# A change to a kernel

A Trainium2 kernel in raw Bass. Each change is traced through the code before it is run; then its result is given, and at the end why.

## The inputs

From the reference program:

~~~python
kernel_name = 'mk_decoder_preln_d1_seqx_r8_0eb1ec'
~~~

The reference program's inputs, by name, type and shape:

~~~text
x: float32 [32, 56, 128]
ctx_1024: float32 [32, 1500, 128]
L0_attn_W_ih: float32 [80, 128]
L0_attn_W_hh: float32 [80, 20]
L0_attn_b_ih: float32 [80]
L0_attn_b_hh: float32 [80]
L0_attn_W_mu: float32 [3, 20]
L0_attn_b_mu: float32 [3]
L0_attn_W_sig: float32 [1, 20]
L0_attn_b_sig: float32 [1]
L0_xattn_WQ: float32 [128, 1024]
L0_xattn_WK: float32 [128, 1024]
L0_xattn_WV: float32 [128, 1024]
L0_xattn_WO: float32 [1024, 128]
L0_xattn_bO: float32 [128]
L0_ffn_W_router: float32 [128, 4]
L0_ffn_W1: float32 [4, 128, 512]
L0_ffn_b1: float32 [4, 512]
L0_ffn_Wo: float32 [512, 128]
L0_ffn_bo: float32 [128]
L0_ffn_ln_gamma: float32 [128]
L0_ffn_ln_beta: float32 [128]
~~~

## The kernel

This version passes the check below. Parts that the changes do not touch are left out, as marked.

~~~python
from contextlib import ExitStack
import concourse.bass as bass
from concourse import mybir
F32 = mybir.dt.float32
F32R = mybir.dt.float32r
I32 = mybir.dt.int32
ALU = mybir.AluOpType
ACT = mybir.ActivationFunctionType
AX = mybir.AxisListType
def decoder_layer(nc, x, ctx_1024, W_ih, W_hh, b_ih, b_hh, W_mu, b_mu, W_sig, b_sig,
                  WQ, WK, WV, WO, bO, W_router, W1, b1, Wo, bo, ln_gamma, ln_beta, out):
    B, S, D = x.shape
# ... lines 13 to 32 left out
    GROUPS = PAIRS // G4
# ... lines 34 to 39 left out
    with ExitStack() as stack:
        def sb(name, shape, dt=F32):
            return stack.enter_context(nc.sbuf_tensor(name, shape, dt))
        ps = stack.enter_context(nc.psum_tensor("ps", [128, 8, 512], F32))
# ... lines 44 to 99 left out
        W = PAIRS * TOK
        gauss_d = cut(W, TOK).rearrange("p (k i) -> p k i", k=PAIRS)
        gauss_w = cut(W, TOK).rearrange("p (k i) -> p k i", k=PAIRS)
# ... lines 103 to 127 left out
        rel = cut(TOK, TOK)
        causal = cut(TOK, TOK)
# ... lines 130 to 144 left out
        seen = sb("seen", [TOK, PAIRS])
        best = sb("best", [TOK, PAIRS])
        logits = sb("logits", [TOK, PAIRS, E])
        is_best = sb("is_best", [TOK, PAIRS, E])
        onehot = sb("onehot", [TOK, PAIRS * E])
        onehot_k = onehot[:].rearrange("p (k e) -> p k e", e=E)
        rows_b = sb("rows_b", [TOK, 2, D])
        y_sb = ctx_raw[0][0:TOK, 0:2 * G4 * D].rearrange("p (n k d) -> p n k d", n=2, k=G4)
        o_sb = ctx_raw[1][0:TOK, 0:2 * G4 * D].rearrange("p (n k d) -> p n k d", n=2, k=G4)
        w1_hi = [ctxT_hi[e // 2][:, e % 2 * FF:(e % 2 + 1) * FF] for e in range(E)]
        w1_lo = [ctxT_lo[e // 2][:, e % 2 * FF:(e % 2 + 1) * FF] for e in range(E)]
        b1_r = sb("b1_r", [128, 2, FF], F32R)
        onehotT = [sb(f"onehotT{q}", [128, GT], F32R)[:] for q in range(GROUPS)]
        xT_halves = x_halves[:].rearrange("p (n t) -> p n t", n=2)
        expert_x = [t[:].rearrange("p (n t) -> p n t", n=2) for t in (*q_hi, *q_lo)]
        s = {name: stack.enter_context(nc.semaphore("s_" + name)) for name in (
            "x_in lstm_w_in attn_w_in ffn_w_in ctx_in0 ctx_in1 nat_in0 nat_in1 out_stored0 out_stored1 "
            "identity_made ones_made minus_made indices_made rel_made causal_made picks_made zeros_made "
# ... lines 163 to 169 stand in the diff
            "ident_r_made scored maxed copied run_turned max_found spread_ps subbed prob_done "
            "prob_added weighted u_act u_dve sums_ps recip_done projected head_added x2_done "
            "pick_e_made pick_e_sb rows_ps rows_copied logit_ps logits_read onehot_step onehot_made onehotT_ps onehotT_sb "
            "w1_hi_done w1_lo_done pads_zeroed b1_hi_done b1_lo_done xT_hi_done xT_lo_done mask_ps masked expert_used hid_ps hid_act "
            "yT_ps yT_sb y_ps y_step y_var y_pow beta_added out_made"
        ).split()}
        def need(eng, name, value):
            if not isinstance(value, int) or value > 0:
                eng.wait_ge(s[name], value)
        PLACES = (".... .... .... .... .... .... t.p. t.p. t.p. ..p. .... ....",
                  ".... .... .... .... .... .... t... t.q. t.q. q.qs sss. ....")
        LAST_PLACES = {(PAIRS - 2, 1): ".... .... .... .... .... .... t.x. t.x. t.l. l.xs lsss ....",
                       (PAIRS - 1, 0): ".... .... .... .... .... .... p.p. p.p. .... .... ooo. ....",
                       (PAIRS - 1, 1): ".... .... .... .... .... .... .... .... .... .... ..k. ..k."}
        PIECES = {"k": "mask", "x": "tokens", "l": "logits", "o": "onehot", "t": "turn", "s": "sums", "p": "project", "q": "query"}
        EARLY = 4
        SUBS_AT = {1: (4, 5), 2: (6,), 3: (7, 8), 4: (9,), 5: (10, 11)}
        EXPS_AT = {0: (2, 3), **SUBS_AT}
# ... lines 188 to 204 left out
        def bank_read(what, which, i, k):
            nb = 2 * i + k + 1
            return {"turn": ("ctxT_lo_done", MP * (nb + 1) + which + 1), "sums": ("recip_done", 4 * i + which + 1),
                    "project": ("head_added", H * (i - 1) + 4 * (which + 1)), "query": ("q_staged", 4 * (i + 2) + which + 1),
                    "tokens": ("xT_sb", 2 * GROUPS + which + 1), "logits": ("logits_read", which + 1),
# ... lines 210 to 215 left out
            before = {SIDE + n: ("subbed", STEPS * (2 * i + k + 1)) for n in range(2)}
            rows = []
            for place, what, which, bank in side_work(i, k):
                rows.append((place, what, which, bank, before[bank]))
                before[bank] = bank_read(what, which, i, k)
            return rows
        def slot_work(i, k, j, places=range(4)):
            return [(what, which, bank) for (slot, place), what, which, bank in side_work(i, k) if slot == j and place in places]
        def sequence(eng, period):
            for k in range(2):
                period(0, k)
            with eng.Fori(1, PAIRS - 2) as i:
                for k in range(2):
                    period(i, k)
            for i in (PAIRS - 2, PAIRS - 1):
                for k in range(2):
                    period(i, k)
        Y_STEPS, Y_READ = 4, 3
# ... lines 234 to 240 stand in the diff
        def _(sp):
            sp.dma_start(resid_k, x.rearrange("b s d -> (b s) d").rearrange("(k p) d -> p k d", p=TOK)).then_inc(s["x_in"], 16)
            sp.dma_start(w_in[0:4 * PE, :], W_ih).then_inc(s["lstm_w_in"], 16)
            sp.dma_start(w_hh_in[0:4 * PE, 0:PE], W_hh).then_inc(s["lstm_w_in"], 16)
            sp.dma_start(w_head_in[0:NB, 0:PE], W_mu).then_inc(s["lstm_w_in"], 16)
            sp.dma_start(w_head_in[NB:NB + 1, 0:PE], W_sig).then_inc(s["lstm_w_in"], 16)
            for column, bias in ((PE, b_ih), (PE + 1, b_hh)):
                sp.dma_start(w_hh_in[0:4 * PE, column:column + 1], bias.rearrange("(n a) -> n a", a=1)).then_inc(s["lstm_w_in"], 16)
            sp.dma_start(w_head_in[0:NB, PE:PE + 1], b_mu.rearrange("(n a) -> n a", a=1)).then_inc(s["lstm_w_in"], 16)
            sp.dma_start(w_head_in[NB:NB + 1, PE:PE + 1], b_sig.rearrange("(n a) -> n a", a=1)).then_inc(s["lstm_w_in"], 16)
            sp.dma_start(wq_raw, WQ).then_inc(s["attn_w_in"], 16)
            sp.dma_start(wk_raw, WK).then_inc(s["attn_w_in"], 16)
            sp.dma_start(wv_raw, WV).then_inc(s["attn_w_in"], 16)
            sp.dma_start(wo_raw[:], WO.rearrange("(c p) n -> p c n", p=128)).then_inc(s["attn_w_in"], 16)
            sp.dma_start(bO_row[:], bO.rearrange("(a n) -> a n", a=1)).then_inc(s["attn_w_in"], 16)
            sp.dma_start(ctx_in[0], ctx_1024[0].rearrange("(p c) d -> p c d", p=CR)).then_inc(s["ctx_in0"], 16)
            for n in range(2):
                sp.dma_start(ctx_nat[n][:], ctx_1024[n].rearrange("(p c) d -> p c d", p=CR)).then_inc(s[f"nat_in{n}"], 16)
# ... lines 259 to 286 left out
        def _(pool):
# ... lines 288 to 300 left out
            def power(count, q):
                tiles = slice(G4 * q, G4 * q + G4)
                pool.wait_ge(s["ln_var"], GROUPS * (count - 1) + q + 1)
                g.tensor_tensor(rstd[:, tiles], veps[:, tiles], minus_half[:, tiles], ALU.pow).then_inc(s["rstd_done"], 1)
            pool.wait_ge(s["minus_made"], 1)
            for q in range(GROUPS):
                power(1, q)
# ... lines 308 to 314 left out
            causal_v = causal.rearrange("p (b i) -> p b i", b=2)
            g.memset(causal, 1.0).then_inc(s["causal_made"], 1)
            pool.wait_ge(s["causal_made"], 1)
            g.affine_select(out=causal_v, in_=causal_v, compare_op=ALU.is_ge, fill=0.0, base=0,
                            pattern=[[-S, 2], [-1, S]], channel_multiplier=1).then_inc(s["causal_made"], 1)
            pool.wait_ge(s["causal_made"], 2)
            g.affine_select(out=causal_v, in_=causal_v, compare_op=ALU.is_ge, fill=0.0, base=S - 1,
                            pattern=[[S, 2], [0, S]], channel_multiplier=-1).then_inc(s["causal_made"], 1)
            g.memset(pick_b, 1.0).then_inc(s["picks_made"], 1)
            g.memset(pick_k, 0.0).then_inc(s["picks_made"], 1)
            pool.wait_ge(s["picks_made"], 2)
            g.affine_select(out=pick_b, in_=pick_b, compare_op=ALU.is_ge, fill=0.0, base=0,
                            pattern=[[-PAIRS, 2], [0, S]], channel_multiplier=1).then_inc(s["picks_made"], 1)
            g.affine_select(out=pick_k, in_=pick_k, compare_op=ALU.not_equal, fill=1.0, base=0,
                            pattern=[[-1, PAIRS]], channel_multiplier=1).then_inc(s["picks_made"], 1)
            pool.wait_ge(s["picks_made"], 4)
            g.affine_select(out=pick_b, in_=pick_b, compare_op=ALU.is_ge, fill=0.0, base=PAIRS - 1,
                            pattern=[[PAIRS, 2], [0, S]], channel_multiplier=-1).then_inc(s["picks_made"], 1)
            g.affine_select(out=pick_k, in_=pick_k, compare_op=ALU.not_equal, fill=1.0, base=-PAIRS,
                            pattern=[[-1, PAIRS]], channel_multiplier=1).then_inc(s["picks_made"], 1)
            g.memset(pick_e_in, 0.0).then_inc(s["pick_e_made"], 1)
# ... lines 336 to 347 stand in the diff
                chunk = [kept(k, j).rearrange("p a (h q) -> p (a h) q", h=HB) for j in range(CH)]
                for j in range(1, CH):
                    need(pool, "prob_done", step_count(b, j))
                    if j == 1:
                        need(pool, "sums_ps", 4 * i)
                    else:
                        need(pool, "prob_added", (CH - 1) * b + j - 1)
                    g.tensor_tensor(summed, chunk[0] if j == 1 else summed, chunk[j], ALU.add).then_inc(s["prob_added"], 1)
                if isinstance(i, int) and i == 0:
                    tiles = slice(k * PAIRS // 2, (k + 1) * PAIRS // 2)
                    if k == 0:
                        need(pool, "ln_done", 2 * GROUPS)
                    g.tensor_tensor(resid_k[:, tiles, :], resid_k[:, tiles, :], bO_b[:, None, :].to_broadcast((TOK, PAIRS // 2, D)), ALU.add).then_inc(s["bO_added"], 1)
                if isinstance(i, int) and i == PAIRS - 2 and k == 0:
                    for q in range(GROUPS - 1):
                        power(3, q)
            sequence(pool, period)
            power(3, GROUPS - 1)
            pool.wait_ge(s["rows_copied"], 1)
            pool.wait_ge(s["ln_done"], 3 * GROUPS)
            for n in range(GROUPS):
                tiles = resid_k[:, G4 * n:G4 * n + G4, :]
                g.tensor_tensor(tiles, tiles, rows_b[:, 1, None, :].to_broadcast((TOK, G4, D)), ALU.add).then_inc(s["beta_added"], 1)
            for n in range(GROUPS):
                tiles = slice(G4 * n, G4 * n + G4)
                pool.wait_ge(s["y_var"], n + 1)
                g.tensor_tensor(rstd[:, tiles], veps[:, tiles], minus_half[:, 0:G4], ALU.pow).then_inc(s["y_pow"], 1)
        @block.tensor
        def _(pe):
# ... lines 377 to 382 left out
            def turn_tokens(banks, count, q):
                pe.wait_ge(s["ln_done"], GROUPS * (count - 1) + q + 1)
                for t in range(G4):
                    m = tr(ps[:, banks[q], t * TOK:(t + 1) * TOK], xnorm[:, G4 * q + t, :], ident[0:TOK, 0:TOK])
                m.then_inc(s["xT_ps"], 1)
            for q in range(GROUPS):
                turn_tokens(TOKEN_BANKS[0], 1, q)
            GATE = (0, 1, 3, 2)
            xT_steps = xT[:].rearrange("d k (b t) -> d t b k", b=2)
            pe.wait_ge(s["xT_sb"], 4)
# ... lines 393 to 399 left out
            def lstm_steps(it, beside=None):
                first, last = isinstance(it, int) and it == 0, isinstance(it, int) and it == ITERS - 1
                for u in range(U8):
# ... lines 403 to 411 left out
                    elif not first:
# ... lines 413 to 415 left out
                    elif not last:
# ... lines 417 to 436 left out
            def router_logits(q, bank):
                if q == 0:
                    pe.wait_ge(s["ffn_w_in"], 16 * 7)
                pe.wait_ge(s["xT_sb"], 2 * GROUPS + q + 1)
# ... lines 441 to 478 left out
            def side(what, which, bank, i, k):
                if what == "turn":
                    turn(i, k, which, bank)
                elif what == "sums":
                    sums(i, which, bank)
                elif what == "project":
                    project(i - 1, which, bank)
                elif what == "query":
                    query(i + 2, which, bank)
                elif what == "tokens":
                    turn_tokens((bank,) * GROUPS, 3, which)
                elif what == "logits":
                    router_logits(which, bank)
                elif what == "onehot":
                    turn_onehot(which, bank)
                elif what == "mask":
# ... lines 495 to 499 left out
            def beside_last(u):
                if u == 0:
                    fold(H // 2 - 1)
                elif u >= 2:
                    need(pe, "ctxT_lo_done", u - 3)
                    turn(-1, (u - 2) // MP, (u - 2) % MP, SIDE + u % 2)
            for gate in range(4):
                input_part(0, gate, 0)
            lstm_steps(0, beside_first)
            with pe.Fori(1, ITERS - 1) as it:
                lstm_steps(it)
            lstm_steps(ITERS - 1, beside_last)
            need(pe, "h_ready", S)
            head(ITERS - 1, U8 - 1).then_inc(s["head_ready"], 1)
            def keep_busy(count, bank):
                for n in range(count):
                    mm(ps[:, bank, 0:WARM], ident[:], qk_w[:, 0:WARM // D, :].rearrange("p h d -> p (h d)"), start=True, stop=True)
            need(pe, "folded_sb", H)
            need(pe, "ctxT_lo_done", 2 * MP - 1)
            keep_busy(4, SIDE)
            pe.wait_ge(s["rows_picked"], 1)
            pe.wait_ge(s["picks_made"], 6)
            mm(ps[0:TOK, 3, 0:PAIRS], mu_l.rearrange("p b j -> p (b j)"), pick_k, start=True, stop=True)
            mm(ps[0:TOK, 3, PAIRS:2 * PAIRS], inv_l.rearrange("p b j -> p (b j)"), pick_k, start=True, stop=True)
# ... lines 524 to 530 stand in the diff
            def self_attention(q):
                pe.wait_ge(s["gaussT_sb"], q + 1)
                for t in range(G4):
                    m = mm(ps[0:TOK, SELF_BANK[q], t * D:(t + 1) * D], gauss_wT[:, G4 * q + t, :], xnorm[:, G4 * q + t, :], start=True, stop=True)
                m.then_inc(s["self_attn_ps"], 1)
            for q in range(GROUPS + 1):
                if q < GROUPS:
                    turn_gauss(q)
                if q:
                    self_attention(q - 1)
            keep_busy(5, SIDE)
            turn_tokens(TOKEN_BANKS[1], 2, 0)
            pe.wait_ge(s["xT_sb"], GROUPS + 1)
            for u in range(4):
                need(pe, "ctxT_lo_done", 2 * MP)
# ... lines 546 to 554 stand in the diff
                        need(pe, "q_lo_done", b + 1)
                        need(pe, "ctxT_lo_done", MP * (b + 1))
                    need(pe, "copied", CH * b + j - 1)
                    need(pe, "maxed", (CH - 1) * (b - 1) + CH - 2 + j if j < 2 else (CH - 1) * b + j - 2)
                rows, cols = slice(j * CR, (j + 1) * CR), slice(half * HALF, (half + 1) * HALF)
                for n, (cx, q) in enumerate(((ctxT_hi, q_hi), (ctxT_hi, q_lo), (ctxT_lo, q_hi))):
                    m = mm(score_ps[j % 2][:, half, :], cx[k][:, rows], q[k][:, cols], start=(n == 0), stop=(n == 2))
                if half == 1:
                    m.then_inc(s["scored"], 1)
            def turn_max(i, k, half):
                b = 2 * i + k
                if half == 0:
                    need(pe, "maxed", (CH - 1) * (b + 1))
                if isinstance(b, int) and b == 0:
                    need(pe, "q_staged", 8)
                else:
                    need(pe, *last_reads(*((i, 0) if k else (i - 1, 1)))[SIDE + half])
                for n in range(4):
                    m = tr(ps[0:QB, SIDE + half, n * CR:(n + 1) * CR], run_max[:, half, n * QB:(n + 1) * QB], ident[0:CR, 0:CR])
# ... lines 574 to 577 left out
                    r = 4 * half + n
                    m = mm(ps[0:CR, SIDE + half, n * QB:(n + 1) * QB], max_all[:, r:r + 1].to_broadcast((QB, CR)), ident_r[:], start=True, stop=True)
                m.then_inc(s["spread_ps"], 1)
            def weigh(i, b, k, j, half):
                if half == 0:
                    if j == 0:
                        need(pe, "u_act", b)
                        need(pe, "u_dve", b)
                        need(pe, f"nat_in{k}", 16 * (i + 1))
                if half == 0 or j == 0:
                    need(pe, "prob_done", step_count(b, j, half))
                m = mm(usum_ps[:, half, :], ctx_nat[k][:, j, :], kept(k, j)[:, half, :], start=(j == 0), stop=(j == CH - 1))
                if half == 1:
                    m.then_inc(s["weighted"], 1)
            for j in range(CH):
                for half in range(2):
                    scores(0, 0, j, half)
                if 4 <= j < 8:
# ... lines 596 to 601 stand in the diff
                last = isinstance(i, int) and i == PAIRS - 1 and k == 1
                work = {(j, p): row for (j, p), *row in side_banks(i, k)}
                def beside(j, p):
                    if (j, p) in work:
                        what, which, bank, (name, value) = work[j, p]
                        need(pe, name, value)
                        side(what, which, bank, i, k)
                for half in range(2):
                    turn_max(i, k, half)
                if not last:
                    for half in range(2):
                        scores(b + 1, 1 - k, 0, half)
                for half in range(2):
                    spread_max(b, half)
                if not last:
                    for half in range(2):
                        scores(b + 1, 1 - k, 1, half)
                for j in range(CH):
# ... lines 620 to 627 left out
            def hidden(n, e):
# ... lines 629 to 631 left out
                for m_ in range(MB):
# ... lines 633 to 642 left out
                    elif m_ == MB - 1:
                        m.then_inc(s["expert_used"], 1)
            def output(n):
                if n == 0:
                    pe.wait_ge(s["xT_sb"], 3 * GROUPS)
# ... lines 648 to 677 left out
            def last_tokens():
                turn_tokens((YT_BANK,) * GROUPS, 3, GROUPS - 1)
# ... lines 680 to 701 left out
        def _(act):
            a = nc.scalar.activation
            def copy_tokens(banks, count, q):
                need(act, "xT_ps", GROUPS * (count - 1) + q + 1)
                a(xT[:, G4 * q:G4 * q + G4, :].rearrange("d k t -> d (k t)"), ps[:, banks[q], 0:GT], ACT.Copy).then_inc(s["xT_sb"], 1)
# ... lines 707 to 710 left out
            for start, stop, half in ((0, 2 * PE, 0.5), (2 * PE, 3 * PE, 1.0), (3 * PE, 4 * PE, 0.5)):
                a(wihT[:, start:stop], ps[:, 3, start:stop], ACT.Copy, scale=half).then_inc(s["lstm_w_sb"], 1)
                a(whhT[0:PE + 2, start:stop], ps[0:PE + 2, 3, 128 + start:128 + stop], ACT.Copy, scale=half / 2).then_inc(s["lstm_w_sb"], 1)
            a(headT[0:PE + 1, :], ps[0:PE + 1, 3, 256:256 + NB + 1], ACT.Copy, scale=0.5).then_inc(s["lstm_w_sb"], 1)
            for q in range(GROUPS):
                copy_tokens(TOKEN_BANKS[0], 1, q)
            def lstm_steps(it, beside=None):
                for u in range(U8):
# ... lines 719 to 723 left out
                    a(cell_t, cell, ACT.Tanh, scale=0.5).then_inc(s["tanhc_ready"], 1)
# ... lines 725 to 742 left out
            def beside_last(u):
                if u == 1:
                    fold_out(H // 2 - 1)
                elif u >= 2:
                    turned_hi(-1, (u - 2) // MP, (u - 2) % MP, SIDE + u % 2)
            lstm_steps(0, beside_first)
            act.wait_ge(s["pick_e_made"], 2)
            a(pick_e[:], pick_e_in, ACT.Copy).then_inc(s["pick_e_sb"], 1)
            act.wait_ge(s["identity_made"], 2)
            a(ident_r[:], ident[0:QB, 0:QB], ACT.Copy).then_inc(s["ident_r_made"], 1)
            with act.Fori(1, ITERS - 1) as it:
                lstm_steps(it)
            lstm_steps(ITERS - 1, beside_last)
            act.wait_ge(s["head_read"], 1)
            a(sig, ps[0:B, 2, 0:S * (NB + 1)].rearrange("p (t n) -> p t n", n=NB + 1)[:, :, NB], ACT.Sigmoid).then_inc(s["sigma_done"], 1)
            def tiles(q):
                return slice(G4 * q, G4 * q + G4)
            def gauss_square(q):
                act.wait_ge(s["gauss_diff"], q + 1)
                a(gauss_w[:, tiles(q), :], gauss_d[:, tiles(q), :], ACT.Square).then_inc(s["gauss_sq"], 1)
            def gauss_exponential(q):
# ... lines 764 to 783 stand in the diff
                a(q_stage[:, :, 4 * which:4 * which + 4, :], ps[:, bank, 0:4 * TOK].rearrange("p (h b q) -> p b h q", h=4, b=2),
                  ACT.Copy).then_inc(s["q_staged"], 1)
            def query_hi(pair, k):
                need(act, "q_staged", 4 * (pair + 1))
                need(act, "scored", CH * (2 * (pair - 1) + k + 1))
                a(q_hi[k][:].rearrange("p (h q) -> p h q", h=H), q_stage[:, k], ACT.Copy).then_inc(s["q_hi_done"], 1)
            def keep_scores(b, k, j):
                need(act, "scored", CH * b + j + 1)
                need(act, "maxed", (CH - 1) * b + j if j else 0)
                before = b - 1 if j else b - 2
                need(act, "weighted", CH * before + j + 1)
                need(act, "prob_added", (CH - 1) * before + max(j, 1))
                a(kept(k, j), score_ps[j % 2], ACT.Copy).then_inc(s["copied"], 1)
            def exponential(b, k, j):
                for part in ((slice(0, 1), slice(1, 2)) if j == 0 else (slice(0, 2),)):
                    need(act, "subbed", step_count(b, j, part.stop - 1))
                    a(kept(k, j)[:, part], kept(k, j)[:, part], ACT.Exp, scale=SCALE).then_inc(s["prob_done"], 1)
            copy_tokens(TOKEN_BANKS[1], 2, 0)
# ... lines 802 to 812 stand in the diff
                need(act, "weighted", CH * (2 * i + k))
                if k == 1:
                    need(act, "projected", 4 * i)
                a(u_sum[:, 0:HB, 1 - k, :], usum_ps[:, 0, :].rearrange("p (h q) -> p h q", h=HB), ACT.Copy).then_inc(s["u_act"], 1)
            def expert_hi(e):
                need(act, "scored", CH * (B - 1 + e // 2))
                a(w1_hi[e], w1_sb[:, e, :], ACT.Copy).then_inc(s["w1_hi_done"], 1)
            def group_halves(n):
                if n == 0:
                    need(act, "weighted", CH * (B - 1) + 1)
                    need(act, "prob_added", (CH - 1) * (B - 1) + 1)
                need(act, "masked", E * n)
                a(xT_halves[:, 0, :], xT[:, G4 * n:G4 * n + G4, :].rearrange("d k t -> d (k t)"), ACT.Copy).then_inc(s["xT_hi_done"], 1)
            def copy_onehot(q, bank):
                need(act, "onehotT_ps", q + 1)
                a(onehotT[q][0:E], ps[0:E, bank, 0:GT], ACT.Copy).then_inc(s["onehotT_sb"], 1)
            def zero_pads():
                for n in range(2):
                    a(b1_r[:, n, :].rearrange("p (m c) -> p m c", m=MB), ident[:, None, :].to_broadcast((128, MB, 128)), ACT.Copy, scale=0.0).then_inc(s["pads_zeroed"], 1)
                for q in range(GROUPS):
                    a(onehotT[q].rearrange("p (m c) -> p m c", m=G4), ident[:, None, 0:TOK].to_broadcast((128, G4, TOK)), ACT.Copy, scale=0.0).then_inc(s["pads_zeroed"], 1)
                act.wait_ge(s["pads_zeroed"], 2 + GROUPS)
            def side_copies(i, k, j, places):
                for what, which, bank in slot_work(i, k, j, places):
                    if what == "turn":
                        turned_hi(i, k, which, bank)
                    elif what == "query":
                        stage_query(i + 2, which, bank)
                    elif what == "tokens":
                        copy_tokens((bank,) * GROUPS, 3, which)
                    elif what == "onehot":
# ... lines 844 to 885 left out
            copy_tokens((YT_BANK,) * GROUPS, 3, GROUPS - 1)
# ... lines 887 to 893 left out
        def _(dve):
# ... lines 895 to 900 left out
            def moments(count, q):
                group = range(G4 * q, G4 * q + G4)
                for t in group:
                    m = v.bn_stats(stats[:, t, :], resid_k[:, t, :])
                norm_step(m)
                for t in group:
                    m = v.bn_aggr(meanvar[:, t, :], stats[:, t, :])
                norm_step(m)
                v.tensor_scalar(veps[:, G4 * q:G4 * q + G4], meanvar[:, G4 * q:G4 * q + G4, 1], 1e-5, None, ALU.add).then_inc(s["ln_var"], 1)
            def scale(count, q):
                dve.wait_ge(s["rstd_done"], GROUPS * (count - 1) + q + 1)
                for t in range(G4 * q, G4 * q + G4):
                    m = v.tensor_scalar(xnorm[:, t, :], resid_k[:, t, :], meanvar[:, t, 0:1], rstd[:, t:t + 1], ALU.subtract, ALU.mult)
                m.then_inc(s["ln_done"], 1)
            def layer_norm(count, before=None):
                for q in range(GROUPS):
                    if before:
                        before(q)
                    moments(count, q)
                    if q:
                        scale(count, q - 1)
                scale(count, GROUPS - 1)
            dve.wait_ge(s["x_in"], 16)
            layer_norm(1)
            gauss_count = [0]
            def then(m):
                gauss_count[0] += 1
                m.then_inc(s["gauss_step"], 1)
                dve.wait_ge(s["gauss_step"], gauss_count[0])
            dve.wait_ge(s["indices_made"], 3)
            v.tensor_copy(jp1, jp1_int)
            v.tensor_copy(i_idx, idx_int)
            then(v.tensor_copy(pos[:, 0:1], p_int))
            dve.wait_ge(s["rel_made"], 2)
# ... lines 935 to 940 stand in the diff
                part = slice(which * MC, (which + 1) * MC)
                need(dve, "ctxT_hi_done", MP * tb + which + 1)
                v.tensor_tensor(ctxT_lo[k][:, part], ps[:, bank, 0:MC], ctxT_hi[k][:, part].bitcast(F32), ALU.subtract).then_inc(s["ctxT_lo_done"], 1)
            def lstm_steps(it, beside=None):
                for u in range(U8):
                    t = U8 * it + u
                    need(dve, "cell_step", 2 * t)
                    need(dve, "tanhg_ready", t + 1)
                    v.scalar_tensor_tensor(cell_parts, gate_act[:, 0:2, :], 1.0, gate_act[:, 3:5, :], ALU.add, ALU.mult).then_inc(s["cell_step"], 1)
                    need(dve, "cell_step", 2 * t + 1)
                    v.scalar_tensor_tensor(cell, cell_parts[:, 1, :], 0.5, cell_parts[:, 0, :], ALU.mult, ALU.add).then_inc(s["cell_step"], 1)
                    need(dve, "tanhc_ready", t + 1)
                    v.scalar_tensor_tensor(lstm_h[0:PE, u, :], gate_act[:, 2, :], 1.0, cell_t, ALU.add, ALU.mult).then_inc(s["h_ready"], 1)
                    if beside:
                        beside(u)
            def beside_last(u):
                if u >= 3:
                    turned_lo(-1, (u - 3) // MP, (u - 3) % MP, SIDE + (u - 1) % 2)
# ... lines 959 to 966 left out
            then(v.scalar_tensor_tensor(mu_t, mu_w[:, 2, :], 1.0 / S, jp1, ALU.mult, ALU.mult))
            then(v.scalar_tensor_tensor(mu_b, mu_w[:, 1, :], 1.0 / S, mu_t, ALU.mult, ALU.add))
            then(v.tensor_tensor_scan(mu, mu_w[:, 0, :], mu_b, 0.0, ALU.mult, ALU.add))
            def over_b(ap):
                return ap[:, None, :].to_broadcast((B, 2, S))
            dve.wait_ge(s["sigma_done"], 1)
            dve.wait_ge(s["picks_made"], 6)
            v.tensor_tensor(mu_l, over_b(mu), pick_b, ALU.mult)
            then(v.scalar_tensor_tensor(sig2, sig, 2.0, sig, ALU.mult, ALU.mult))
            then(v.reciprocal(inv2s, sig2))
            v.tensor_tensor(inv_l, over_b(inv2s), pick_b, ALU.mult).then_inc(s["rows_picked"], 1)
            turned_lo(-1, 1, MP - 1, SIDE + 1)
            dve.wait_ge(s["pick_ps"], 1)
            v.tensor_copy(bO_b[:], ps[0:TOK, 3, 128:128 + D]).then_inc(s["picks_read"], 1)
            then(v.tensor_copy(mu_tok.rearrange("p a k -> p (a k)"), ps[0:TOK, 3, 0:2 * PAIRS]))
            def tiles(q):
                return slice(G4 * q, G4 * q + G4)
            def over_k(ap):
                return ap[:, None, :].to_broadcast((TOK, G4, TOK))
            def over_i(ap, q):
                return ap[:, tiles(q), None].to_broadcast((TOK, G4, TOK))
            def gauss_difference(q):
                v.tensor_tensor(gauss_d[:, tiles(q), :], over_k(rel), over_i(mu_tok[:, 0, :], q), ALU.subtract).then_inc(s["gauss_diff"], 1)
# ... lines 990 to 1012 stand in the diff
                for t in range(G4):
                    tile = G4 * q + t
                    m = v.scalar_tensor_tensor(resid_k[:, tile, :], ps[0:TOK, SELF_BANK[q], t * D:(t + 1) * D], wsum[:, tile:tile + 1],
# ... lines 1016 to 1022 stand in the diff
                                q_hi[k][:].bitcast(F32).rearrange("p (h q) -> p h q", h=H), ALU.subtract).then_inc(s["q_lo_done"], 1)
            def run_maximum(b, k, j):
                need(dve, "scored", CH * b + j + 1)
                if j == 1:
                    need(dve, "copied", CH * b + 1)
                    need(dve, "run_turned", 2 * b)
                else:
                    need(dve, "maxed", (CH - 1) * b + j - 1)
                v.tensor_tensor(run_max, kept(k, 0) if j == 1 else run_max, score_ps[j % 2], ALU.max).then_inc(s["maxed"], 1)
            def find_max(b, half):
                need(dve, "run_turned", 2 * b + half + 1)
                need(dve, "spread_ps", 2 * (b - 1) + half + 1)
                v.tensor_reduce(max_all[:, 4 * half:4 * half + 4], ps[0:QB, SIDE + half, 0:4 * CR].rearrange("p (n l) -> p n l", n=4),
                                AX.X, ALU.max).then_inc(s["max_found"], 1)
            def subtract_max(b, k, j):
                need(dve, "copied", CH * b + j + 1)
                for part in ((slice(0, 1), slice(1, 2)) if j == 0 else (slice(0, 2),)):
                    need(dve, "spread_ps", 2 * b + part.stop)
                    v.tensor_tensor(kept(k, j)[:, part], kept(k, j)[:, part], ps[0:CR, SIDE + part.start:SIDE + part.stop, 0:HALF],
# ... lines 1042 to 1050 left out
            def add_heads(pair, which, bank):
# ... lines 1052 to 1056 left out
                for n in range(4):
                    h = 4 * which + n
                    product, scale = ps[0:TOK, bank, n * D:(n + 1) * D], sum_recip[:, h:h + 1]
                    if h >= 2:
                        need(dve, "head_added", H * pair + h - 1)
                    if h == 1:
                        m = v.tensor_scalar(odd_heads[:], product, scale, None, ALU.mult)
                    elif h % 2:
                        m = v.scalar_tensor_tensor(odd_heads[:], product, scale, odd_heads[:], ALU.mult, ALU.add)
                    else:
                        m = v.scalar_tensor_tensor(tile, product, scale, tile, ALU.mult, ALU.add)
                    m.then_inc(s["head_added"], 1)
                if which == 3:
                    need(dve, "head_added", H * (pair + 1))
                    v.tensor_tensor(tile, tile, odd_heads[:], ALU.add).then_inc(s["x2_done"], 1)
# ... lines 1072 to 1076 left out
            def choose_experts(lo, hi):
# ... lines 1078 to 1083 left out
                for e in range(1, E):
                    m = v.scalar_tensor_tensor(onehot_k[:, x, e], seen[:, x], 0.5, is_best[:, x, e], ALU.is_lt, ALU.mult)
# ... lines 1086 to 1097 left out
            def mask_tokens(n, e):
# ... lines 1099 to 1105 left out
                elif n:
                    dve.wait_ge(s["hid_ps"], MB * n)
                v.tensor_tensor(expert_x[e], xT_halves.bitcast(F32), ps[:, mask_bank(e), None, 0:GT].to_broadcast((128, 2, GT)), ALU.mult).then_inc(s["masked"], 1)
# ... lines 1109 to 1111 left out
            def beside_last_pairs(i, k, j):
                if i == PAIRS - 2:
                    if k == 0 and 6 <= j < 9:
                        moments(3, j - 6)
                    elif k == 0 and j == 10:
                        scale(3, 0)
                        scale(3, 1)
                    elif k == 1 and j == 8:
                        scale(3, 2)
                elif k == 0:
# ... lines 1122 to 1124 left out
                    elif j == 9:
                        choose_experts(0, G4 * (GROUPS - 1))
                    elif j == 10:
                        dve.wait_ge(s["b1_hi_done"], 1)
                        v.tensor_tensor(b1_r[0:E, 1, :], b1_sb[:], b1_r[0:E, 0, :].bitcast(F32), ALU.subtract).then_inc(s["b1_lo_done"], 1)
                elif 8 <= j < 10:
                    expert_lo(j - 6)
                elif 10 <= j < 12:
                    mask_tokens(0, j - 10)
            def late_turns(i, k, j):
                for what, which, bank in slot_work(i, k, j):
                    if what == "turn":
                        turned_lo(i, k, which, bank)
            def side_reads(i, k, j, places):
                for what, which, bank in slot_work(i, k, j, places):
                    if what == "sums":
                        invert_sums(i, which, bank)
                    elif what == "project":
                        add_heads(i - 1, which, bank)
# ... lines 1144 to 1152 stand in the diff
                last_pair = isinstance(i, int) and i == PAIRS - 1
                for half in range(2):
                    find_max(b, half)
                if not first:
                    take_u(i, k)
                for j in range(EARLY):
                    subtract_max(b, k, j)
                for j in range(1, CH):
                    if not (last_pair and k == 1):
                        run_maximum(b + 1, 1 - k, j)
                    for n in SUBS_AT.get(j, ()):
                        subtract_max(b, k, n)
                    if j == (6 if k else 9) and not last_pair:
                        query_lo(i + 1, k)
                    late_turns(i, k, j)
                    if isinstance(i, int) and i >= PAIRS - 2:
                        beside_last_pairs(i, k, j)
                    side_reads(i, k, j, range(4))
# ... lines 1171 to 1179 left out
            def take_output(n):
                dve.wait_ge(s["yT_ps"], n + 1)
                need(dve, "y_ps", n - 1)
                v.scalar_tensor_tensor(yT_sb[n % 2], ps[:, YT_BANK, 0:GT], bo_sb[:, 0:1], xT[:, G4 * n:G4 * n + G4, :].rearrange("d k t -> d (k t)"),
                                       ALU.add, ALU.add).then_inc(s["yT_sb"], 1)
            def output_tiles(n):
                return ps[0:TOK, Y_BANK, :].rearrange("p (k d) -> p k d", k=G4), slice(G4 * n, G4 * n + G4)
            def output_moments(n):
                y_ps, tiles = output_tiles(n)
# ... lines 1189 to 1195 left out
                v.tensor_scalar(veps[:, tiles], meanvar[:, 0:G4, 1], 1e-12, None, ALU.add).then_inc(s["y_var"], 1)
            def scale_output(n):
                y_ps, tiles = output_tiles(n)
                y = y_sb[:, n % 2]
                dve.wait_ge(s["y_pow"], n + 1)
                for t in range(G4):
                    m = v.tensor_scalar(y[:, t, :], y_ps[:, t, :], meanvar[:, t, 0:1], rstd[:, G4 * n + t:G4 * n + t + 1], ALU.subtract, ALU.mult)
                step(m)
                assert y_count[0] == Y_STEPS * n + Y_READ
            def add_output(n):
                y_ps, tiles = output_tiles(n)
                y, o = y_sb[:, n % 2], o_sb[:, n % 2]
                step(v.tensor_tensor(y, y, over_t(0), ALU.mult))
# ... lines 1209 to 1211 left out
                v.tensor_tensor(o, y, resid_k[:, tiles, :], ALU.add).then_inc(s["out_made"], 1)
# ... lines 1213 to 1226 left out
            moments(3, last_group)
            mask_tokens(1, 2)
            scale(3, last_group)
# ... lines 1230 to 1277 left out
~~~

## The check

Each version is built for the chip and then run in the instruction-level simulator with its race detector on. The run must end, and the outputs must be finite and agree with the reference within bounds. A version can fail by a data race, a semaphore race, a deadlock, NaN or inf, wrong values, a read of memory that it has not written, or a refusal by the build. The simulator fills memory that was never written with NaN and refuses most reads of bytes that still belong to an earlier tile. The race detector takes semaphore waits and drains, with what follows from them, as order. Queue order serves between TensorE's matmuls and transposes, except in the row-tile case below; on another engine it does not order a compute instruction's write after an earlier compute instruction's read, whatever the distance. It also counts as data races, when nothing orders them, two engines on one PSUM bank and 32-partition quadrant, reads included; two matmuls from different row tiles of one tiling mode into one bank and quadrant; and two Pool instructions in which different Q7 cores both read or both write the same 16 partitions, the cores being counted from each operand's start partition. A wait on an engine's compute instruction covers its earlier compute instructions. Most reads of SBUF or PSUM bytes last written under another tensor's name are refused, padding included.

## Change 1, to the kernel above

~~~diff
--- before.py
+++ after.py
@@ -163,7 +163,7 @@
             "biased_cleared table_loaded lstm_w_ps lstm_w_sb "
             "ln_step ln_var rstd_done ln_done xT_ps xT_sb "
             "gates_ready tanhg_ready cell_step tanhc_ready h_ready head_ready head_read "
-            "sigma_done pick_ps picks_read gauss_step rows_picked gauss_diff gauss_sq gauss_arg gauss_exp gauss_ready gauss_w2 "
+            "sigma_done pick_ps picks_read gauss_step rows_picked gauss_diff gauss_sq gauss_arg gauss_exp gauss_w2 "
             "norm_in norm_done gaussT_ps gaussT_sb self_attn_ps x1_done bO_added "
             "turned_w turned_w_sb folded folded_sb bits_set "
             "ctxT_ps ctxT_hi_done ctxT_lo_done q_ps q_staged q_hi_done q_lo_done "
@@ -234,7 +234,9 @@
         YT_BANK, Y_BANK = 4, 5
         WARM = 256
         FOLD_BANK = 4
-        SELF_BANK = (4, 5, 0, 1)
+        SELF_BANK = (0, 1, 4, 5)
+        FAR = 1e15
+        TOKENS_AT = {5: 2, 9: 3}
         TOKEN_BANKS = ((4, 5, 6, 7), (2, 3, 4, 5), (0, 1, 2, 3))
         block = stack.enter_context(nc.Block())
         @block.sync
@@ -336,12 +338,18 @@
             pool.wait_ge(s["pick_e_made"], 1)
             g.affine_select(out=pick_e_in, in_=pick_e_in, compare_op=ALU.not_equal, fill=1.0, base=0,
                             pattern=[[-1, E], [0, 128]], channel_multiplier=1).then_inc(s["pick_e_made"], 1)
-            for q in range(GROUPS):
+            def norm(q):
                 tiles = slice(G4 * q, G4 * q + G4)
                 pool.wait_ge(s["norm_in"], q + 1)
                 g.tensor_tensor(wsum[:, tiles], wsum[:, tiles], minus_half[:, tiles], ALU.pow).then_inc(s["norm_done"], 1)
-            for q in range(GROUPS):
-                power(2, q)
+            norm(0)
+            norm(1)
+            power(2, 0)
+            norm(2)
+            power(2, 1)
+            norm(3)
+            power(2, 2)
+            power(2, 3)
             def period(i, k):
                 b = 2 * i + k
                 summed = prob_sum[:, :, k, :]
@@ -524,7 +532,7 @@
             mm(ps[0:TOK, 3, 128:128 + D], ones[0:1, 0:TOK], bO_row[:], start=True, stop=True).then_inc(s["pick_ps"], 1)
             keep_busy(5, SIDE)
             def turn_gauss(q):
-                pe.wait_ge(s["gauss_ready"], q + 1)
+                pe.wait_ge(s["gauss_exp"], q + 1)
                 for t in range(G4):
                     m = tr(ps[0:TOK, q, t * TOK:(t + 1) * TOK], gauss_w[:, G4 * q + t, :], ident[0:TOK, 0:TOK])
                 m.then_inc(s["gaussT_ps"], 1)
@@ -546,9 +554,8 @@
                 if u > 1:
                     need(pe, "q_staged", u - 1)
                 query(0, u, SIDE + u % 2)
-            for q in range(1, GROUPS):
-                turn_tokens(TOKEN_BANKS[1], 2, q)
-            pe.wait_ge(s["xT_sb"], 2 * GROUPS)
+            turn_tokens(TOKEN_BANKS[1], 2, 1)
+            pe.wait_ge(s["xT_sb"], GROUPS + 2)
             def scores(b, k, j, half):
                 if half == 0:
                     if j == 0:
@@ -596,6 +603,9 @@
                     n = j - 4
                     need(pe, "q_staged", 4 + max(n - 1, 0))
                     query(1, n, SIDE + n % 2)
+                if j in TOKENS_AT:
+                    turn_tokens(TOKEN_BANKS[1], 2, TOKENS_AT[j])
+            pe.wait_ge(s["xT_sb"], 2 * GROUPS)
             pe.wait_ge(s["ident_r_made"], 1)
             def period(i, k):
                 b = 2 * i + k
@@ -764,20 +774,18 @@
                 act.wait_ge(s["gauss_arg"], q + 1)
                 a(gauss_w[:, tiles(q), :], gauss_d[:, tiles(q), :], ACT.Exp, scale=-1.0).then_inc(s["gauss_exp"], 1)
             def gauss_weight_square(q):
-                act.wait_ge(s["gauss_ready"], q + 1)
+                act.wait_ge(s["gauss_exp"], q + 1)
                 a(gauss_d[:, tiles(q), :], gauss_w[:, tiles(q), :], ACT.Square).then_inc(s["gauss_w2"], 1)
             def copy_gauss(q):
                 act.wait_ge(s["gaussT_ps"], q + 1)
                 a(gauss_wT[:, tiles(q), :].rearrange("p k t -> p (k t)"), ps[0:TOK, q, 0:GT], ACT.Copy).then_inc(s["gaussT_sb"], 1)
-            for n in range(GROUPS + 3):
+            for n in range(GROUPS + 1):
                 if n < GROUPS:
                     gauss_square(n)
-                if 0 <= n - 1 < GROUPS:
+                if n:
                     gauss_exponential(n - 1)
-                if 0 <= n - 2 < GROUPS:
-                    gauss_weight_square(n - 2)
-                if n >= 3:
-                    copy_gauss(n - 3)
+                    gauss_weight_square(n - 1)
+                    copy_gauss(n - 1)
             def stage_query(pair, which, bank):
                 need(act, "q_ps", 4 * pair + which + 1)
                 need(act, "q_lo_done", 2 * pair)
@@ -802,11 +810,12 @@
             for u in range(4):
                 stage_query(0, u, SIDE + u % 2)
             query_hi(0, 0)
-            for q in range(1, GROUPS):
-                copy_tokens(TOKEN_BANKS[1], 2, q)
+            copy_tokens(TOKEN_BANKS[1], 2, 1)
             query_hi(0, 1)
             for j in range(CH):
                 keep_scores(0, 0, j)
+                if j in TOKENS_AT:
+                    copy_tokens(TOKEN_BANKS[1], 2, TOKENS_AT[j])
                 if 4 <= j < 8:
                     stage_query(1, j - 4, SIDE + j % 2)
             def take_u(i, k):
@@ -935,6 +944,9 @@
             then(v.tensor_tensor(pos[:, 2:3], pos[:, 0:1], pos[:, 1:2], ALU.add))
             then(v.reciprocal(pos[:, 3:4], pos[:, 2:3]))
             then(v.tensor_scalar(rel, i_idx, pos[:, 3:4], None, ALU.mult))
+            dve.wait_ge(s["causal_made"], 3)
+            then(v.tensor_scalar(causal, causal, -FAR, FAR, ALU.mult, ALU.add))
+            then(v.tensor_tensor(rel, rel, causal, ALU.add))
             dve.wait_ge(s["zeros_made"], 3)
             def turned_lo(i, k, which, bank):
                 tb = 2 * (i + 1) + k
@@ -990,23 +1002,17 @@
             def gauss_argument(q):
                 dve.wait_ge(s["gauss_sq"], q + 1)
                 v.tensor_tensor(gauss_d[:, tiles(q), :], gauss_w[:, tiles(q), :], over_i(mu_tok[:, 1, :], q), ALU.mult).then_inc(s["gauss_arg"], 1)
-            def gauss_mask(q):
-                dve.wait_ge(s["gauss_exp"], q + 1)
-                v.tensor_tensor(gauss_w[:, tiles(q), :], gauss_w[:, tiles(q), :], over_k(causal), ALU.mult).then_inc(s["gauss_ready"], 1)
             def gauss_norm(q):
                 dve.wait_ge(s["gauss_w2"], q + 1)
                 then(v.tensor_reduce(wsum[:, tiles(q)], gauss_d[:, tiles(q), :], AX.X, ALU.add))
                 v.tensor_scalar(wsum[:, tiles(q)], wsum[:, tiles(q)], 1e-24, None, ALU.max).then_inc(s["norm_in"], 1)
-            dve.wait_ge(s["causal_made"], 3)
-            for n in range(GROUPS + 3):
-                if n < GROUPS:
-                    gauss_difference(n)
-                if 0 <= n - 1 < GROUPS:
+            for n in range(GROUPS):
+                gauss_difference(n)
+                if n:
                     gauss_argument(n - 1)
-                if 0 <= n - 2 < GROUPS:
-                    gauss_mask(n - 2)
-                if n >= 3:
-                    gauss_norm(n - 3)
+            gauss_norm(0)
+            gauss_argument(GROUPS - 1)
+            gauss_norm(1)
             def add_self_attention(q):
                 dve.wait_ge(s["norm_done"], q + 1)
                 dve.wait_ge(s["self_attn_ps"], q + 1)
@@ -1016,7 +1022,11 @@
                                                resid_k[:, tile, :], ALU.mult, ALU.add)
                 m.then_inc(s["x1_done"], 1)
                 dve.wait_ge(s["x1_done"], q + 1)
-            layer_norm(2, add_self_attention)
+            for q in range(2):
+                add_self_attention(q)
+                moments(2, q)
+                gauss_norm(2 + q)
+                scale(2, q)
             def query_lo(pair, k):
                 need(dve, "q_hi_done", 2 * pair + k + 1)
                 v.tensor_tensor(q_lo[k][:].rearrange("p (h q) -> p h q", h=H), q_stage[:, k],
@@ -1144,9 +1154,17 @@
                     elif what == "logits":
                         read_logits(which, bank)
             query_lo(0, 0)
-            query_lo(0, 1)
             for j in range(1, CH):
                 run_maximum(0, 0, j)
+                q = 2 if j < 4 else 3
+                if j in (1, 4):
+                    add_self_attention(q)
+                elif j in (2, 5):
+                    moments(2, q)
+                elif j in (3, 6):
+                    scale(2, q)
+                elif j == 7:
+                    query_lo(0, 1)
             def period(i, k):
                 b = 2 * i + k
                 first = isinstance(i, int) and i == 0 and k == 0
~~~

### Trace

1. The hunks in order.
 - Semaphore list: `gauss_ready` is dropped.
 - Constants: `SELF_BANK` becomes (0, 1, 4, 5); `FAR` and `TOKENS_AT = {5: 2, 9: 3}` are new.
 - Pool: `norm` and `power(2, q)` are interleaved (`wsum`, `rstd`).
 - PE `turn_gauss`: it waits on `gauss_exp`.
 - PE token turns: of groups 1 to 3, only group 1 is turned before the scores; the wait becomes `xT_sb` GROUPS + 2.
 - PE first score loop: groups 2 and 3 are turned at j = 5 and 9, then comes a wait on `xT_sb` 2 * GROUPS.
 - ACT gauss loop: GROUPS + 1 trips, with the weight square behind `gauss_exp`.
 - ACT token copies: groups 2 and 3 move into the first `keep_scores` loop.
 - DVE: `causal` is turned into 0 or FAR and added to `rel`.
 - DVE: `gauss_mask` goes, and the gauss loop and layer norm 2 are re-ordered.
 - DVE: in the first `run_maximum` loop, groups 2 and 3 of the norm are spread over j = 1..6, and `query_lo(0, 1)` moves from before the loop to j = 7.

2. Mask arithmetic. Where `causal` is 1, `causal * -FAR + FAR` gives -1e15 + 1e15 = 0; where it is 0 it gives 1e15. Added to `rel`, a masked entry squares to about 1e30. `sig` comes out of a sigmoid, so `inv2s` is above 0.5 and exp(-large) is 0. Overflow would need an `inv2s` in the hundreds of millions. For order, `dve.wait_ge(s["causal_made"], 3)` precedes the in-place write, and each `then` waits for its own increment. The kept entries of `rel` are unchanged, so the weights agree with the old product.

3. Does removing `gauss_ready` leave `gauss_w` or `gauss_d` unordered? For q = 0: DVE writes `gauss_d` (`gauss_diff` 1), ACT squares it into `gauss_w` (`gauss_sq` 1), DVE multiplies into `gauss_d` (`gauss_arg` 1), and ACT takes Exp into `gauss_w` (`gauss_exp` 1). The ACT square back into `gauss_d` waits on `gauss_exp` 1, which also covers Exp's read of `gauss_d`. PE's transpose waits on the same value. Nothing writes `gauss_w` after that, and DVE reads `gauss_d` after `gauss_w2`. Ordered.

4. PSUM with the new `SELF_BANK`. PE issues turn 0 (bank 0), turn 1 (bank 1), self 0 (bank 0), turn 2 (bank 2), self 1 (bank 1), turn 3 (bank 3), self 2 (bank 4), self 3 (bank 5). Self 0 waits for `gaussT_sb` 1, which is ACT's read of bank 0; self 1 waits for 2. The Trainium skill's PSUM page says two engines on one bank and quadrant collide, reads included; these waits keep them apart. Token group 2 goes to bank 4 only after `ln_done` GROUPS + 3, behind DVE's read of bank 4. Group 3 and bank 5 follow the same way. The definitions of `score_ps` and `usum_ps` are left out, so their bank numbers are not confirmed here.

5. Pool against DVE. Pool runs norm 0, norm 1, power 0, norm 2, power 1, norm 3, power 2, power 3. DVE runs norm input 0, argument 3, norm input 1, then add 0, moments 0, norm input 2, scale 0, add 1, moments 1, norm input 3, scale 1. Scale 0 needs power 0, which stands behind norm 1, already fed. Scale 1 needs power 1, which stands behind norm 2, fed before scale 0. Scales 2 and 3 need powers 2 and 3, behind norm 3, fed before scale 1. No cycle here.

6. Does the move of `query_lo(0, 1)` starve anyone? `query_lo(pair, k)` increments `q_lo_done` by one, so after `query_lo(0, 0)` it reads 1, and it reaches 2 only at `elif j == 7: query_lo(0, 1)`, issued on DVE after `run_maximum(0, 0, 7)`. Its waiters are these:
 - `scores` for b = 1 needs `q_lo_done` 2, but only after this loop.
 - ACT's `stage_query(pair, ...)` has `need(act, "q_lo_done", 2 * pair)`. ACT calls `stage_query(1, j - 4, ...)` for j = 4..7, inside the first `keep_scores` loop, so pair = 1 needs `q_lo_done` 2.

7. The loops by hand for b = 0.
 - ACT, j = 0..4: `keep_scores(0, 0, 4)` needs `scored` 5 and `maxed` 4. Both arrive, so `copied` reaches 5. Next `stage_query(1, 0)` waits for `q_ps` 5 and `q_lo_done` 2. `q_ps` 5 comes from PE at j = 4; `q_lo_done` is 1. ACT stops there with `q_staged` at 4.
 - PE, j = 5: `scores` needs `copied` 4 and `maxed` 3, both met, so `scored` is 6. `query(1, 1)` needs `q_staged` 4 + 0, met. `turn_tokens` for group 2 needs `ln_done` GROUPS + 3, given by `scale(2, 2)` at DVE's j = 3.
 - PE, j = 6: `scores` needs `copied` 5 and `maxed` 4, met, so `scored` is 7. Then `need(pe, "q_staged", 4 + max(n - 1, 0))` with n = 2 asks for 5. It is 4, so PE stops. Even without that stop, j = 7 would ask for `copied` 6, and ACT has given 5.
 - DVE, j = 6: `run_maximum` needs `scored` 7, met, and `scale(2, 3)` follows. At j = 7, `run_maximum` needs `scored` 8, so DVE stops before `query_lo(0, 1)`.

8. Can another increment open the cycle? The only other printed calls of `query_lo` are `query_lo(0, 0)`, already counted, and `query_lo(i + 1, k)` in the DVE period, which follows this loop. `copied` and `q_staged` come from ACT, which is held, and `scored` from PE, which is held. Before the change both `query_lo(0, 0)` and `query_lo(0, 1)` preceded the loop, so `q_lo_done` stood at 2 before ACT reached j = 4. The skill's PSUM page calls ScalarE and VectorE queues strict FIFO, so neither engine can pass its blocked instruction.

9. The remaining place: `TOKENS_AT` at j = 9 is never reached. `scale(2, 3)` at DVE's j = 6 would have fed it, so that placement adds no fault.

10. Weighing. The mask, the semaphore removal and the self-attention bank swap close. The ring ACT (`q_lo_done` 2) → DVE (`scored` 8) → PE (`q_staged` 5) → ACT arises from fixed counts on every schedule, before any output is stored. The forecast is a hang in the first score loop.

Verdict before the run: it deadlocks (chance of passing: 2 in 100).

### Result

The version deadlocked.

~~~text
DeadlockException: Deadlock detected!
simulate(): machine quiescent with 23 timeline(s) still parked — deadlock:
  Core 0: DVE waits for PE, PE waits for ACT, ACT waits for DVE.
  The program has branches, so an instruction said to be still to come may never run.
  Core 0: DVE is stuck at I-5275 (EventSemaphore, just before kernel.py:1041): s_scored (Sem165) is 7 and must be >= 8. PE I-1193 (Matmult, kernel.py:568) would add 1, but comes 10 instructions after I-1182, where PE is stuck; 88 more instructions would add to it.
  Core 0: PE is stuck at I-1182 (Matmult, kernel.py:484): s_q_staged (Sem161) is 4 and must be >= 5. ACT I-3698 (Activation, kernel.py:792) would add 1, but ACT is stuck at it; 11 more instructions would add to it.
  Core 0: ACT is stuck at I-3698 (Activation, kernel.py:792): s_q_lo_done (Sem163) is 1 and must be >= 2. DVE I-5278 (TensorTensor, kernel.py:10
~~~

## Trying a fix

Step 7 found this ring: DVE at `s_scored` 7 of 8, PE at `s_q_staged` 4 of 5, ACT at `s_q_lo_done` 1 of 2. The repair must issue `query_lo(0, 1)` before ACT needs it; j = 3 keeps it inside the loop.

~~~diff
--- before.py
+++ after.py
@@ -1164,6 +1164,6 @@
                 elif j in (3, 6):
                     scale(2, q)
-                elif j == 7:
-                    query_lo(0, 1)
+                    if j == 3:
+                        query_lo(0, 1)
             def period(i, k):
                 b = 2 * i + k
~~~

At j = 3 DVE needs `scored` 4, which precedes ACT's first `stage_query(1, 0)`. `query_lo(0, 1)` waits for `q_hi_done` 2, which ACT gives before its score loop, so no ring returns. The `q_lo_done` counts stay as they were. The remaining risk is a fault that the hang hid: `wsum` and `xnorm` now live into the loop, and left-out lines could place them over score storage. Chance of passing: 84 in 100.

The patched version passed the check.

The pass confirms that the ring is open and that no hidden fault shows; the patched version was not run on a chip. The patch cures the fault with no new wait and gives up the late place at j = 7. "The repair must issue `query_lo(0, 1)` before ACT needs it" is too strict: by the counts j = 4 to 6 would only hold ACT a while, since `run_maximum(0, 0, 6)` needs `scored` 7, which PE gives.

## Why change 1 failed

The rule is that a wait can never be met when every increment that could still meet it stands behind the waiting engine's own progress past that wait. It comes from the code's semaphore counts and in-order issue on each engine. Before the change, `query_lo(0, 1)` stood ahead of the loop, so nothing in the loop could hold it back.

A chip would hang too (not run): the Trainium skill's hang-debugging page names unsatisfiable waits as a cause of hangs.

The trace in hindsight. The forecast was right. Steps 6 and 7 decided it: they found the moved `query_lo(0, 1)` and the counts at which the engines stop. Step 4 left the banks of `score_ps` and `usum_ps` open because their definitions are not printed. The stop does not settle that by itself; the patched version, which keeps `SELF_BANK = (0, 1, 4, 5)` and `TOKENS_AT`, clears it for the simulator.

To carry over. When a producer is moved later on its engine, list every wait, on any engine, that needs its increment. Check that none of them must be passed before the producer itself can issue.
